# A change to a kernel

A Trainium2 kernel in raw Bass. Each change is traced through the code before it is run; then its result is given, and at the end why.

## The inputs

From the reference program:

~~~python
kernel_name = 'mk_xattn_ffn_d1_seqx_r2_a729a8'
~~~

The reference program's inputs, by name, type and shape:

~~~text
x: float32 [8, 1024, 512]
ctx_768: float32 [8, 64, 384]
L0_xattn_Wq: float32 [512, 512]
L0_xattn_bq: float32 [512]
L0_xattn_Wk: float32 [384, 512]
L0_xattn_bk: float32 [512]
L0_xattn_Wv: float32 [384, 512]
L0_xattn_bv: float32 [512]
L0_xattn_Wo: float32 [512, 512]
L0_xattn_bo: float32 [512]
L0_ffn_W1: float32 [512, 2048]
L0_ffn_b1: float32 [2048]
L0_ffn_quantum_phases: float32 [2048]
L0_ffn_quantum_weights_real: float32 [2048]
L0_ffn_quantum_weights_imag: float32 [2048]
L0_ffn_W2: float32 [2048, 512]
L0_ffn_b2: float32 [512]
~~~

## The kernel

This version passes the check below. Parts that the changes do not touch are left out, as marked.

~~~python
from contextlib import ExitStack
import math
import numpy as np
import concourse.bass as bass
from concourse import mybir
F32 = mybir.dt.float32
F32R = mybir.dt.float32r
I32 = mybir.dt.int32
ALU = mybir.AluOpType
ACT = mybir.ActivationFunctionType
AX_X = mybir.AxisListType.X
P = 128
BANKS, BANK = 8, 512
B, N, C = 8, 1024, 512
HEADS, KEYS, CK = 16, 64, 384
FF = 2048
D = C // HEADS
SCALE = float(D) ** -0.5
CLAMP = 10000.0
EPS = 1e-5
TOK = 512
TILES = B * N // TOK
TPB = N // TOK
NB = TOK // P
KC = C // P
KK = CK // P
HG = P // D
GROUPS = TILES * KC
GB = TPB * KC
SG = HG * KEYS
PAIRS = HG // 2
FC = FF // P
HALF1 = FC // 2
ROUND = 1.5 * 2.0 ** 23
TWO_PI = 2.0 * math.pi
SIN_SCALE = 6.283185
PI_DOWN = 3.1415925
PI_A = 6.28125
PI_B = float(np.float32(np.round((TWO_PI - PI_A) * 2.0 ** 20) / 2.0 ** 20))
PI_C = TWO_PI - PI_A - PI_B
LAG_A = 2
LAG_B = 3
SCORE_BUFS = 3
STAGE = 2
ACTS = LAG_B + 1
XBUFS = 2
O_BUFS = 7
M_STEP, U_STEP = 5, 7
STEPS_A = GROUPS + LAG_A + NB
LN_AT, LN_AT0 = 5, 2
LAST_AT = 12, 1
TURN_AFTER = 5
GUARDED = TILES - 2
CONSTS = 7
WARM = 30, 2
PAR_REDUCED = 19
S_BANKS = NB * SG // BANK
TURNED = 2
def ring(at):
    return 2 + at % 6
def step_at(i):
    return 5 * i + KC * (i > KC - 2)
def pt_bank(i, j):
    return ring(step_at(i) + j)
def q_bank(i):
    return ring(step_at(i - 1) + 2) if i else 5
def xt_bank(T, k):
    return XT0_BANKS[k] if T == 0 else ring(step_at(KC - 2) + 3 + k)
def y_bank(i):
    return ring(step_at(i) + 3) if i < GROUPS else LAST_Y_BANKS[i - GROUPS]
def o_bank(i):
    return ring(step_at(i) + 4 + KC * has_burst(i))
LAST_Y_BANKS = (5, 4, 7, 6, 5, 4)
XT0_BANKS = (3, 4, 6, 7)
K_BANKS, K_STEPS = (2, 3, 7, 5), (None, None, None, 1)
V_BANKS, V_STEPS = (2, 6, 2, 7), (0, 0, 1, 2)
K_SPLIT_STEPS = (None, None, 0, 1)
V_SPLIT_STEPS = (0, 1, 2, 3)
WO_STEPS = (3, 4, 5, 5)
WARM_BANK = 1
M_BANK = U_BANK = 4
Y2_BANK = NB
def has_burst(i):
    return i == KC - 2
def has_turned(i):
    return i % KC == KC - 2 and TURNED <= i // KC + 1 < TILES
def xattn_ffn(nc, x, ctxt, wq, bq, wk, bk, wv, bv, wo, bo, w1, b1, phases, w_real, w_imag,
# ... lines 88 to 92 left out
    with stack:
        def sem(name):
            return stack.enter_context(nc.semaphore(name))
        def sems(name, n):
            return [sem(f"{name}{i}") for i in range(n)]
        def sbuf(where, name, shape, dt=F32):
            return where.enter_context(nc.sbuf_tensor(name, shape, dt))
# ... lines 100 to 111 left out
        row_ok = sbuf(stack, "row_ok", [P, 1])
# ... lines 113 to 115 left out
        squares = sbuf(stack, "squares", [P, 2 * GROUPS])
        not_nan = sbuf(stack, "not_nan", [P, 2 * GROUPS])
# ... lines 118 to 139 left out
        EARLY = 2 * KC * C + KC * B * KEYS + 2 * KC * SG + 2 * 2 * TOK
# ... lines 141 to 143 left out
        prob = sbuf(pa, "prob", [P, SCORE_BUFS, NB * HG, KEYS])
# ... lines 145 to 163 left out
        res = sbuf(pa, "res", [P, NB, C])
# ... lines 165 to 168 left out
        inv = sbuf(pa, "inv", [P, 2, NB * HG])
# ... lines 170 to 191 left out
        psum = stack.enter_context(nc.psum_tensor("psum", [P, BANKS, BANK], F32))
# ... lines 193 to 204 left out
        vn_stored = sem("vn_stored")
        vbd_in = sems("vbd_in", PAIRS)
        bq_scaled = sem("bq_scaled")
        vm_psum, vm_done, vm_hi_done, vm_lo_done = (sem(n) for n in ("vm_psum", "vm_done", "vm_hi_done", "vm_lo_done"))
# ... lines 209 to 212 left out
        res_in, x1_stored = sems("res_in", NB), sems("x1_stored", NB)
# ... lines 214 to 224 left out
        s_psum, clip_done, square_done = sem("s_psum"), sem("clip_done"), sem("square_done")
        top_done, shift_done, exp_done = sem("top_done"), sem("shift_done"), sem("exp_done")
        total_done, inv_done, prob_done = sem("total_done"), sem("inv_done"), sem("prob_done")
        pt_psum, pt_hi_done, pt_lo_done = sem("pt_psum"), sem("pt_hi_done"), sem("pt_lo_done")
        o_psum, o_hi_done, o_lo_done = sem("o_psum"), sem("o_hi_done"), sem("o_lo_done")
        y_psum, y_done = sem("y_psum"), sem("y_done")
        nan_step, nan_psum, nan_count = (sem(n) for n in ("nan_step", "nan_psum", "nan_count"))
# ... lines 232 to 243 left out
        FFN_CHUNKS = len(ffn_chunks)
        w1_split = {f: SPLIT0 + n + 1 for n, (kind, f) in enumerate(ffn_chunks) if kind == "w1"}
        w2_split = {f: SPLIT0 + n + 1 for n, (kind, f) in enumerate(ffn_chunks) if kind == "w2"}
        def chunk_source(n):
            kind, f = ffn_chunks[n]
            return w1[f] if kind == "w1" else w2[f * P:(f + 1) * P, :]
        def as_chunk(n, row):
            return row.rearrange("p (k m) -> p k m", m=P) if ffn_chunks[n][0] == "w1" else row
        def chunk_home(n):
            kind, f = ffn_chunks[n]
            if kind == "w2":
                return w2_hi[:, f, :], w2_lo[:, f, :]
            return (w1a_hi[:, f], w1a_lo[:, f]) if f < HALF1 else (w1b_hi[:, f - HALF1], w1b_lo[:, f - HALF1])
        def later_chunks(j):
            return range(min(HALF1 + STAGE * j, FFN_CHUNKS), min(HALF1 + STAGE * (j + 1), FFN_CHUNKS))
        def x_loads(T):
            return 16 * ((T + 1) // XBUFS - (T >= TILES and T % XBUFS == 0))
        def normalised(T):
            return x_sb[T % XBUFS] if T < TILES else xn
        def stats_blocks(i):
            if i < 2:
                return i + 1, range(NB)
            t, n = divmod(i, KC)
            return t + 2, half_blocks(n) if t and n < 2 and t + 2 < TILES else range(0)
        def scaled_tile(i):
            T = i // KC + 2
            return 1 if i == 1 else T if i % KC == KC - 1 and T < TILES else None
        def by_pair(row):
            return row.rearrange("p (g c) -> p g c", g=2)
        def half_blocks(part):
            return range(part * NB // 2, (part + 1) * NB // 2)
        SQ = 32
        xn_squares = xn[:].rearrange("p n c -> p (n c)").rearrange("p (q n j) -> p n q j", n=NB, j=SQ)
        to_turn = xn[:].rearrange("p n c -> p (n c)").rearrange("p (k b h x) -> p h k b x", k=KC, b=NB, h=2)
        def turn_place(t, half):
            return stage[:].rearrange("p s c -> p (s c)") if t else turned_early[:, half, :]
        def turned(t, half):
            return turn_place(t, half).rearrange("p (b k x) -> p k b x", b=NB, k=KC)
        def squares_out(t, half):
            return turn_place(t, half).rearrange("p (b y) -> p b y", b=NB)
# ... lines 284 to 288 left out
        def rows_to_turn(T, half):
            return x_sb[T % XBUFS][:, 2 * half:2 * half + 2, :].rearrange("p n (k b j) -> p k b n j", k=KC, b=NB)
        def kt_turned(half):
            return kt_squares[:, half * 2 * C:(half + 1) * 2 * C].rearrange("p (b k n j) -> p k b n j", b=NB, k=KC, n=2)
        def kt_squares_out(half):
            return kt_squares[:, half * 2 * C:(half + 1) * 2 * C].rearrange("p (b y) -> p b y", b=NB)
        def x_flat(T):
            return x_sb[T % XBUFS][:].rearrange("p n c -> p (n c)")
        def x_squares_in(T, half):
            return x_flat(T).rearrange("p (q h x) -> p h q x", q=KC * NB, h=2)[:, half]
        def x_channels(T, k):
            return x_flat(T).rearrange("p (a k n i) -> p k n a i", k=KC, a=NB, i=SQ)[:, k]
        def by_square(tokens):
            return tokens.rearrange("p (n a i) -> p n a i", n=NB, a=NB)
        def ln_at(t):
            return LN_AT if t else LN_AT0
        def turn_at(t, half):
            return ln_at(t) + TURN_AFTER + (2 if t else 1) * half
        block = stack.enter_context(nc.Block())
        @block.sync
        def _(sp):
            def load_chunk(n):
                if n >= STAGE:
                    sp.wait_ge(w_lo_done, SPLIT0 + n - STAGE + 1)
                sp.dma_start(as_chunk(n, stage[:, n % STAGE, :]), chunk_source(n)).then_inc(stage_in[n % STAGE], 16)
            def load_x(t):
                if t >= XBUFS:
                    sp.wait_ge(xt_lo_done, KC * (t - XBUFS + 1))
                sp.dma_start(x_sb[t % XBUFS][:], x_rows[t]).then_inc(x_in[t % XBUFS], 16)
            def carry_squares(T):
                for half in range(2):
                    sp.wait_ge(a_turned, 2 * (T - TURNED) + half + 1)
                    if T > TURNED:
                        sp.wait_ge(a_back[half], 16 * (T - TURNED))
                    for a in range(NB):
                        sp.dma_start(moved_out[half, a], kt_squares_out(half)[a * SQ:(a + 1) * SQ])\
                            .then_inc(a_moved[half], 16)
                for half in range(2):
                    sp.wait_ge(a_moved[half], 16 * NB * (T - TURNED + 1))
                    sp.dma_start(x_squares_in(T, half), moved_in[half]).then_inc(a_back[half], 16)
            def store_keys(g):
                sp.wait_ge(kt_lo_done, g + 1)
                sp.dma_start(k_dram[:, g], kt[:, g % 2].bitcast(F32)).then_inc(kt_stored[g], 16)
            def place_first_keys(g):
                sp.wait_ge(kt_lo_done, g + 1)
                sp.wait_ge(kbd_zeroed, 1)
                for h in range(HG):
                    rows, cols = slice(h * D, (h + 1) * D), slice(h * KEYS, (h + 1) * KEYS)
                    sp.dma_start(kbd[rows, g, :, cols].bitcast(F32), kt[rows, g % 2, :, 0:KEYS].bitcast(F32))\
                        .then_inc(kbd_first[g], 16)
            def place_keys(b, pair):
                groups = slice(2 * pair, 2 * pair + 2)
                if b == 1:
                    for g in range(2 * pair, 2 * pair + 2):
                        sp.wait_ge(kt_stored[g], 16)
                sp.wait_ge(s_psum, S_BANKS * (b * GB - KC + 2 * pair + 2))
                for h in range(HG):
                    rows, cols = slice(h * D, (h + 1) * D), slice(h * KEYS, (h + 1) * KEYS)
                    sp.dma_start(kbd[rows, groups, :, cols].bitcast(F32),
                                 k_dram[rows, groups, :, b * KEYS:(b + 1) * KEYS]).then_inc(kbd_in[pair], 16)
            def store_values(n):
                sp.wait_ge(vn_lo_done, n + 1)
                sp.dma_start(v_dram[2 * n:2 * n + 2].rearrange("b k g s c -> (b k) g s c"), v_parts[:].bitcast(F32))\
                    .then_inc(vn_stored, 16)
            def place_values(b, pair):
                if b == 0:
                    sp.wait_ge(vbd_zeroed, 1)
                    sp.wait_ge(vn_stored, 16)
                else:
                    sp.wait_ge(o_psum, b * GB - KC + 2 * pair + 2)
                    sp.wait_ge(vn_stored, 16 * (b // 2 + 1))
                for half in range(2):
                    places = vbd[half * KEYS:(half + 1) * KEYS, pair].bitcast(F32).rearrange("p s g (j c) -> p (s g j) c", j=PAIRS)
                    cols = slice(half * D, (half + 1) * D)
                    values = v_dram[b][:, pair].rearrange("k s (q c) -> k (s q) c", c=2 * D)
                    sp.dma_start(places[:, :, cols], values[:, :, cols]).then_inc(vbd_in[pair], 16)
# ... lines 365 to 372 left out
            for k in range(KC):
                sp.dma_start(res[:, k, :], wo[k * P:(k + 1) * P, :]).then_inc(wo_in[k], 16)
            place_first_keys(0)
            load_x(1)
# ... lines 377 to 392 left out
            for n in range(2, B // 2):
                store_values(n)
            carry_squares(TURNED)
            sp.wait_ge(w_lo_done, 2 * KC)
            for blk in range(NB):
                sp.dma_start(res[:, blk, :], x_rows[0][:, blk, :]).then_inc(res_in[blk], 16)
            for n in range(TILES * NB):
                t, blk = divmod(n, NB)
                b, T = n // GB + 1, n // NB + 3
                if blk == NB - 1 and T < TILES:
                    carry_squares(T)
                if b < B:
                    if n % GB == 0:
                        place_keys(b, 0)
                    if n % GB == 2:
                        place_keys(b, 1)
                    if n == 2:
                        sp.wait_ge(u_done, 1)
                        sp.dma_start(u_dram, u_sb[:]).then_inc(u_stored, 16)
                    if n % GB == 3:
                        place_values(b, 0)
                    if n % GB == 5:
                        place_values(b, 1)
                sp.wait_ge(y_done, n + 1)
                sp.dma_start(x1_rows[t][:, blk, :], res[:, blk, :]).then_inc(x1_stored[blk], 16)
                if 0 < n < TILES * NB - NB + 1:
                    t1, blk1 = divmod(n + NB - 1, NB)
                    sp.wait_ge(x1_stored[blk1], 16 * t1)
                    sp.dma_start(res[:, blk1, :], x_rows[t1][:, blk1, :]).then_inc(res_in[blk1], 16)
                if blk == 1 and t + 4 < TILES:
                    load_x(t + 4)
                if blk == NB - 1 and t < HALF1:
                    load_chunk(STAGE + t)
                if n == NB * GUARDED + 1:
                    sp.wait_ge(guard_done, 1)
                    sp.wait_ge(xt_lo_done, KC * TILES)
                    for blk1 in range(NB):
                        sp.dma_start(x_sb[0][:, blk1, :], x1_rows[0][:, blk1, :]).then_inc(x1_in[blk1], 16)
                    sp.dma_start(x_sb[1][:], x1_rows[1]).then_inc(x_in[1], 16)
            sp.wait_ge(s_psum, S_BANKS * GROUPS)
            sp.dma_start(b2_row[:], b2.partition_broadcast(P)).then_inc(b2_in, 16)
            def store_squares(t, half):
                sp.wait_ge(turn_done, 2 * t + half + 1)
                if t:
                    sp.wait_ge(turned_in[half], 16 * t)
                for a in range(NB):
                    sp.dma_start(moved_out[half, a], squares_out(t, half)[a * SQ:(a + 1) * SQ])\
                        .then_inc(moved[half], 16)
# ... lines 441 to 469 left out
        def _(pool):
# ... lines 471 to 478 left out
            pool.wait_ge(const_ready, 4)
            pool.memset(pick[:], 1.0 / KEYS).then_inc(const_ready, 1)
            for half in range(2):
                pool.wait_ge(const_ready, 5 + half)
                pool.memset(pick[half * KEYS:(half + 1) * KEYS, 1 - half:2 - half], 0.0).then_inc(const_ready, 1)
            pool.wait_ge(const_ready, CONSTS)
            pool.memset(vbd[:].bitcast(F32), 0.0).then_inc(vbd_zeroed, 1)
            def rsqrt(T):
                pool.wait_ge(eps_done, T + 1)
                if T >= 2:
                    pool.wait_ge(xn_done, T - 1)
                pool.tensor_tensor(rstd[:, T % 2, :], var_eps[:, T % 2, :], minus_half[:], ALU.pow)\
                    .then_inc(rstd_done, 1)
            def values_to_lo(n):
                pool.wait_ge(vn_hi_done, n + 1)
                pool.tensor_tensor(v_parts[:, :, 1, :], by_pair(v_sb[:, n, :]), v_parts[:, :, 0, :].bitcast(F32), ALU.subtract)\
                    .then_inc(vn_lo_done, 1)
            def q_to_lo(i):
                pool.wait_ge(q_hi_done, i + 1)
                pool.tensor_tensor(q_lo[:, i % 2, :], q_full[:], q_hi[:, i % 2, :].bitcast(F32), ALU.subtract)\
                    .then_inc(q_lo_done, 1)
            def add_output_bias(t, n):
                tile = x_sb[t % XBUFS]
                if t:
                    pool.wait_ge(x_in[t % XBUFS], x_loads(TILES + t))
                else:
                    pool.wait_ge(x1_in[n], 16)
                if t == 0 and n == 0:
                    pool.wait_ge(bo_in, 16)
                pool.tensor_tensor(tile[:, n, :], tile[:, n, :], bo_row[:], ALU.add).then_inc(x1_whole, 1)
            def add_last_bias(t, n):
                tile = x_sb[t % XBUFS]
                pool.wait_ge(xn_done, TILES + t + 1)
                pool.wait_ge(x1_whole, NB * t + n + 1)
                if t == 0 and n == 0:
                    pool.wait_ge(b2_in, 16)
                pool.tensor_tensor(tile[:, n, :], tile[:, n, :], b2_row[:], ALU.add).then_inc(x_biased, 1)
            rsqrt(0)
            def reduce_phase(dst, src, tmp, part, done):
                pool.tensor_scalar(tmp, src, 1.0 / TWO_PI, ROUND, ALU.mult, ALU.add).then_inc(par_step, 1)
                pool.wait_ge(par_step, done + 1)
                pool.tensor_scalar(tmp, tmp, ROUND, None, ALU.subtract).then_inc(par_step, 1)
                pool.wait_ge(par_step, done + 2)
                for n, two_pi_part in enumerate((PI_A, PI_B, PI_C)):
                    pool.tensor_scalar(part, tmp, -two_pi_part, None, ALU.mult).then_inc(par_step, 1)
                    pool.wait_ge(par_step, done + 3 + 2 * n)
                    pool.tensor_tensor(dst, dst if n else src, part, ALU.add).then_inc(par_step, 1)
                    pool.wait_ge(par_step, done + 4 + 2 * n)
            pool.wait_ge(par_in, 64)
            reduce_phase(red[:, 1, :], par[:, 0, :], red[:, 0, :], red[:, 5, :], 0)
            pool.tensor_scalar(red[:, 2, :], red[:, 1, :], math.pi / 2, None, ALU.add).then_inc(par_step, 1)
            pool.wait_ge(par_step, 9)
            reduce_phase(red[:, 7, :], red[:, 2, :], red[:, 0, :], red[:, 5, :], 9)
            pool.tensor_scalar(red[:, 3, :], red[:, 1, :], PI_DOWN, -PI_DOWN, ALU.min, ALU.max).then_inc(par_step, 1)
            pool.tensor_scalar(red[:, 4, :], red[:, 7, :], PI_DOWN, -PI_DOWN, ALU.min, ALU.max).then_inc(par_step, 1)
            pool.wait_ge(par_step, PAR_REDUCED)
            pool.tensor_scalar(red[:, 6, :], par[:, 3, :], 0.1, None, ALU.mult).then_inc(par_step, 1)
            pool.wait_ge(par_step, PAR_REDUCED + 1)
            pool.tensor_tensor(red[:, 2, :], red[:, 6, :], red[:, 1, :], ALU.add).then_inc(par_step, 1)
            pool.wait_ge(par_step, PAR_REDUCED + 2)
            pool.tensor_scalar(u_shift[:], red[:, 2, :], 1.0 / TWO_PI, None, ALU.mult).then_inc(par_step, 1)
            for i in range(GROUPS + 1):
                if i:
                    rows = prob[:, (i - 1) % SCORE_BUFS]
                    pool.wait_ge(exp_done, i)
                    if i >= 2:
                        pool.wait_ge(total_done, i - 1)
                    pool.tensor_tensor(halves[:], rows[:, :, 0:KEYS // 2], rows[:, :, KEYS // 2:KEYS], ALU.add)\
                        .then_inc(halves_done, 1)
                if i - 1 in V_SPLIT_STEPS:
                    values_to_lo(V_SPLIT_STEPS.index(i - 1))
                if scaled_tile(i):
                    rsqrt(scaled_tile(i))
                if i:
                    pool.wait_ge(inv_done, i)
                    rows = prob[:, (i - 1) % SCORE_BUFS]
                    pool.tensor_tensor(rows, rows, inv[:, (i - 1) % 2, :].unsqueeze(2)
                                       .to_broadcast([P, NB * HG, KEYS]), ALU.mult).then_inc(prob_done, 1)
                if i < GROUPS:
                    pool.wait_ge(top_done, i + 1)
                    rows = prob[:, i % SCORE_BUFS]
                    pool.tensor_tensor(rows, rows, top[:, i % 2, :].unsqueeze(2).to_broadcast([P, NB * HG, KEYS]),
                                       ALU.subtract).then_inc(shift_done, 1)
                if i + 1 < GROUPS:
                    q_to_lo(i + 1)
            pool.wait_ge(nan_count, 1)
            count = pool.alloc_register("rows_without_nan")
            pool.reg_load(count, ok_count[0:1, 0:1])
            def uniform(n, rows, tile, u_row, b):
                if n:
                    pool.wait_ge(fix_out, 16 * n)
                pool.dma_start(tile, rows(x_rows)).then_inc(fix_in, 16)
                pool.dma_start(u_row, u_dram[b].partition_broadcast(P)).then_inc(fix_in, 16)
                pool.wait_ge(fix_in, 32 * (n + 1))
                pool.tensor_tensor(tile, tile, u_row.unsqueeze(1).to_broadcast([P, tile.shape[1], C]), ALU.add)\
                    .then_inc(fix_add, 1)
                pool.wait_ge(fix_add, n + 1)
                pool.dma_start(rows(x1_rows), tile).then_inc(fix_out, 16)
            with pool.If_ne(count, P):
                pool.wait_ge(xt_lo_done, KC * TILES)
# ... lines 579 to 619 left out
        def _(act):
            act.dma_start(bq_sb[:], bq).then_inc(bq_in, 16)
            act.dma_start(bk_sb[:], bk).then_inc(bk_in, 16)
            for n, vector in enumerate((phases, w_real, w_imag, b1)):
                act.dma_start(par[:, n, :], vector).then_inc(par_in, 16)
            def split_hi(n):
                act.wait_ge(stage_in[n % STAGE], 16 * (n // STAGE + 1))
                act.activation(chunk_home(n)[0], as_chunk(n, stage[:, n % STAGE, :]), ACT.Copy).then_inc(w_hi_done, 1)
            def xt_to_hi(T, k, bank):
                act.wait_ge(xt_psum, min(T, TURNED) * KC + k + 1)
                act.activation(xt_hi[:, k, :], psum[:, bank, :], ACT.Copy).then_inc(xt_hi_done, 1)
            def layer_rows(T, blocks):
                if 0 < T < TILES:
                    act.wait_ge(x_in[T % XBUFS], x_loads(T))
                act.wait_ge(shift_rows_done, T + 1)
                if T == TILES:
                    act.wait_ge(s_psum, S_BANKS * GROUPS)
                if T == TILES + 1:
                    act.wait_ge(xt_psum, KC * (TURNED + 1))
                if T > TILES + 1:
                    act.wait_ge(xt_lo_done, KC * T)
                for n in blocks:
                    rows, to = x_sb[T % XBUFS][:, n, :], normalised(T)[:, n, :]
                    if T > TILES:
                        rows, to = rows.rearrange("p (q j) -> p q j", j=SQ), xn_squares[:, n]
                    last = act.activation(to, rows, ACT.Identity, bias=shift_rows[:, T % 2, n:n + 1],
                                          scale=rstd[:, T % 2, n:n + 1])
                last.then_inc(xn_done if NB - 1 in blocks or T == 0 else xn_half, 1)
            def q_to_hi(i):
                act.wait_ge(q_psum, i + 1)
                if i == 0:
                    act.wait_ge(bq_scaled, 1)
                else:
                    act.wait_ge(q_lo_done, i)
                act.activation(q_full[:], psum[:, q_bank(i), :], ACT.Identity, bias=bq_sb[:, i % KC:i % KC + 1])\
                    .then_inc(q_full_done, 1)
                if i >= 2:
                    act.wait_ge(s_psum, S_BANKS * (i - 1))
                act.wait_ge(q_full_done, i + 1)
                act.activation(q_hi[:, i % 2, :], q_full[:], ACT.Copy).then_inc(q_hi_done, 1)
            def values_to_hi(n):
                act.wait_ge(vn_done, n + 1)
                if n:
                    act.wait_ge(vn_stored, 16 * n)
                act.activation(v_parts[:, :, 0, :], by_pair(v_sb[:, n, :]), ACT.Copy).then_inc(vn_hi_done, 1)
            act.wait_ge(bq_in, 16)
# ... lines 666 to 671 left out
            def weights_to_hi(hi, raw, raw_in):
                act.wait_ge(raw_in, 16)
                for k in range(KK):
                    act.activation(hi[:, k, :], raw[:, k, :], ACT.Copy).then_inc(kv_hi_done, 1)
            def keys_to_hi(g):
                act.wait_ge(kt_psum, g + 1)
                if g == 0:
                    act.wait_ge(bk_in, 16)
                if g >= 2:
                    act.wait_ge(kt_stored[g - 2], 16)
                    act.wait_ge(kbd_first[g - 2], 16 * HG)
                act.activation(kt[:, g % 2, 0, :], psum[:, K_BANKS[g], :], ACT.Identity, bias=bk_sb[:, g:g + 1])\
                    .then_inc(kt_hi_done, 1)
# ... lines 685 to 691 left out
                    keys_to_hi(0)
            weights_to_hi(wv_hi, wv_sb, vw_in)
            keys_to_hi(1)
            q_to_hi(0)
            for i in range(GROUPS + LAG_A):
                t, g = divmod(i, KC)
                late = i - LAG_A
                if g == 0 and TURNED <= t + 1 < TILES:
                    layer_rows(t + 1, range(NB))
                if i < GROUPS:
                    for half in range(S_BANKS):
                        act.wait_ge(clip_done, S_BANKS * i + half + 1)
                        scores = psum[:, half, :]
                        act.activation(scores, scores, ACT.Square,
                                       accum_out=squares[:, S_BANKS * i + half:S_BANKS * i + half + 1])\
                            .then_inc(square_done, 1)
                if late >= 0:
                    for j in range(PAIRS):
                        act.wait_ge(pt_psum, late * PAIRS + j + 1)
# ... lines 711 to 715 left out
                if i < GROUPS:
                    act.wait_ge(shift_done, i + 1)
                    rows = prob[:, i % SCORE_BUFS]
                    act.activation(rows, rows, ACT.Exp).then_inc(exp_done, 1)
                if i in K_SPLIT_STEPS:
                    keys_to_hi(K_SPLIT_STEPS.index(i))
# ... lines 722 to 727 left out
                if has_turned(i):
                    act.wait_ge(q_psum, KC * (t + 1))
                    for half in range(2):
                        act.wait_ge(a_back[half], 16 * (t + 2 - TURNED))
                    for k in range(KC):
                        act.activation(by_square(xt_hi[:, k, :]), x_channels(t + 1, k), ACT.Copy).then_inc(xt_hi_done, 1)
                if i == M_STEP + 1:
                    act.wait_ge(vm_done, 1)
                    act.activation(vm_hi, v_mean[:].unsqueeze(2).to_broadcast([P, KC, P // B, B]), ACT.Copy)\
                        .then_inc(vm_hi_done, 1)
                if g == KC - 1 and 1 <= t <= HALF1:
                    if t == 1:
                        act.wait_ge(vm_psum, 1)
                        act.wait_ge(vn_stored, 16 * (B // 2))
                    split_hi(t - 1)
                if late >= 0:
                    act.wait_ge(o_psum, late + 1)
                    if late == O_BUFS - 1:
                        act.wait_ge(u_psum, 1)
                    if late >= O_BUFS:
                        act.wait_ge(y_psum, NB * ((late - O_BUFS) // KC + 1))
                    act.activation(o_hi[:, late % O_BUFS, :], psum[:, o_bank(i), :], ACT.Copy).then_inc(o_hi_done, 1)
                if i in V_SPLIT_STEPS:
                    values_to_hi(V_SPLIT_STEPS.index(i))
                for k in range(KC):
                    if WO_STEPS[k] == i + 1:
                        act.wait_ge(wo_in[k], 16)
                        act.activation(wo_hi[:, k, :], res[:, k, :], ACT.Copy).then_inc(w_hi_done, 1)
            act.wait_ge(par_step, PAR_REDUCED + 3)
            act.activation(red[:, 5, :], red[:, 3, :], ACT.Sin)
# ... lines 758 to 762 left out
            def finish(j):
                act.wait_ge(frac_done, j + 1)
                act.activation(frac[:, j % 2, :], frac[:, j % 2, :], ACT.Sin, scale=SIN_SCALE).then_inc(sin_done, 1)
                act.wait_ge(wave_done, j + 1)
                if j >= ACTS:
                    act.wait_ge(f_psum, j - ACTS + 1)
                act.activation(act_hi[:, j % ACTS, :], hid[:, j % 2, :], ACT.Relu).then_inc(act_hi_done, 1)
# ... lines 770 to 798 left out
        def _(dve):
            def layer_stats(T, blocks):
                if T and T != TILES:
                    dve.wait_ge(x_in[T % XBUFS], x_loads(T))
                if T >= 2:
                    dve.wait_ge(shift_rows_done, T - 1)
                for n in blocks:
                    if T >= TILES:
                        dve.wait_ge(x1_whole, NB * (T - TILES) + n + 1)
                    if T == 0:
                        dve.wait_ge(x0_in[n], 16)
                    dve.bn_stats(stats[:, T % 2, n, :], x_sb[T % XBUFS][:, n, :]).then_inc(stats_raw, 1)
                if NB - 1 in blocks:
                    dve.wait_ge(stats_raw, NB * (T + 1))
                    for n in range(NB):
                        last = dve.bn_aggr(mv[:, T % 2, n, :], stats[:, T % 2, n, :])
                    last.then_inc(stats_done, 1)
                    dve.wait_ge(stats_done, T + 1)
                    dve.tensor_scalar(var_eps[:, T % 2, :], mv[:, T % 2, :, 1], EPS, None, ALU.add)\
                        .then_inc(eps_done, 1)
            def layer_shift(T):
                dve.wait_ge(rstd_done, T + 1)
                dve.scalar_tensor_tensor(out=shift_rows[:, T % 2, :], in0=mv[:, T % 2, :, 0], scalar=-1.0,
                                         in1=rstd[:, T % 2, :], op0=ALU.mult, op1=ALU.mult)\
                    .then_inc(shift_rows_done, 1)
            def xt_to_lo(T, k, bank):
                dve.wait_ge(xt_hi_done, T * KC + k + 1)
                dve.tensor_tensor(xt_lo[:, k, :], psum[:, bank, :], xt_hi[:, k, :].bitcast(F32), ALU.subtract)\
                    .then_inc(xt_lo_done, 1)
            def turn_rows(T, half):
                dve.wait_ge(xn_done, T + 1)
                if T == TURNED:
                    for g in range(2, KC):
                        dve.wait_ge(kt_stored[g], 16)
                        dve.wait_ge(kbd_first[g], 16 * HG)
                else:
                    dve.wait_ge(a_moved[half], 16 * NB * (T - TURNED))
                dve.transpose(kt_turned(half), rows_to_turn(T, half)).then_inc(a_turned, 1)
            def split_lo(n):
                hi, lo = chunk_home(n)
                dve.wait_ge(w_hi_done, SPLIT0 + n + 1)
                for half in range(2):
                    if ffn_chunks[n] == ("w2", FC - 4 + 2 * half):
                        dve.wait_ge(moved[half], 16 * NB)
                dve.scalar_tensor_tensor(out=lo, in0=as_chunk(n, stage[:, n % STAGE, :]), scalar=1.0,
                                         in1=hi.bitcast(F32), op0=ALU.mult, op1=ALU.subtract).then_inc(w_lo_done, 1)
            w_re, w_im = par[:, 1, :], par[:, 2, :]
            dve.memset(kbd[:].bitcast(F32), 0.0).then_inc(kbd_zeroed, 1)
# ... lines 847 to 857 left out
            def keys_to_lo(g):
                dve.wait_ge(kt_hi_done, g + 1)
                dve.scalar_tensor_tensor(out=kt[:, g % 2, 1, :], in0=psum[:, K_BANKS[g], :], scalar=bk_sb[:, g:g + 1],
                                         in1=kt[:, g % 2, 0, :].bitcast(F32), op0=ALU.add, op1=ALU.subtract)\
                    .then_inc(kt_lo_done, 1)
            def values_rows(n):
                dve.wait_ge(vn_psum, n + 1)
                if n == 0:
                    dve.wait_ge(bv_row_in, 16)
                dve.tensor_tensor(v_sb[:, n, :], psum[:, V_BANKS[n], :], bv_row[:], ALU.add).then_inc(vn_done, 1)
            def weights_to_lo(lo, raw, hi, done):
                for k in range(KK):
                    dve.wait_ge(kv_hi_done, done + k + 1)
                    dve.tensor_tensor(lo[:, k, :], raw[:, k, :], hi[:, k, :].bitcast(F32), ALU.subtract)\
                        .then_inc(kv_lo_done, 1)
# ... lines 873 to 876 left out
                dve.scalar_tensor_tensor(out=wq_lo[:, k, :], in0=wq_raw[:, k * C:(k + 1) * C], scalar=SCALE,
                                         in1=wq_hi[:, k, :].bitcast(F32), op0=ALU.mult, op1=ALU.subtract)\
                    .then_inc(w_lo_done, 1)
                if k == 1:
                    keys_to_lo(0)
            weights_to_lo(wv_lo, wv_sb, wv_hi, KK)
            keys_to_lo(1)
            dve.wait_ge(q_hi_done, 1)
            dve.tensor_tensor(q_lo[:, 0, :], q_full[:], q_hi[:, 0, :].bitcast(F32), ALU.subtract).then_inc(q_lo_done, 1)
            for i in range(STEPS_A):
                t, g = divmod(i, KC)
                late = i - LAG_A
                if 1 <= late <= GROUPS:
                    dve.wait_ge(o_hi_done, late)
                    slot = (late - 1) % O_BUFS
                    dve.tensor_tensor(o_lo[:, slot, :], psum[:, o_bank(i - 1), :], o_hi[:, slot, :].bitcast(F32),
                                      ALU.subtract).then_inc(o_lo_done, 1)
                if 1 <= i <= GROUPS:
                    dve.wait_ge(halves_done, i)
                    if i >= 3:
                        dve.wait_ge(prob_done, i - 2)
                    dve.reduce_sum(total[:, (i - 1) % 2, :], halves[:], AX_X).then_inc(total_done, 1)
                    dve.wait_ge(total_done, i)
                    dve.reciprocal(inv[:, (i - 1) % 2, :], total[:, (i - 1) % 2, :]).then_inc(inv_done, 1)
                if i == GROUPS:
                    dve.wait_ge(square_done, S_BANKS * GROUPS)
                    dve.tensor_tensor(not_nan[:], squares[:], squares[:], ALU.is_equal).then_inc(nan_step, 1)
                    dve.wait_ge(nan_step, 1)
                    dve.tensor_reduce(row_ok[:], not_nan[:], AX_X, ALU.min).then_inc(nan_step, 1)
                if i < GROUPS:
                    if i >= SCORE_BUFS:
                        dve.wait_ge(pt_psum, PAIRS * (i - SCORE_BUFS + 1))
                    for half in range(S_BANKS):
                        rows = NB * HG // S_BANKS
                        dve.wait_ge(s_psum, S_BANKS * i + half + 1)
                        dve.tensor_scalar(prob[:, i % SCORE_BUFS, half * rows:(half + 1) * rows, :]
                                          .rearrange("p h k -> p (h k)"), psum[:, half, :], CLAMP, -CLAMP,
                                          ALU.min, ALU.max).then_inc(clip_done, 1)
                    dve.wait_ge(clip_done, S_BANKS * (i + 1))
                    if i >= 2:
                        dve.wait_ge(shift_done, i - 1)
                    dve.reduce_max(top[:, i % 2, :], prob[:, i % SCORE_BUFS], AX_X).then_inc(top_done, 1)
                if scaled_tile(i):
                    layer_shift(scaled_tile(i))
                if g == 1 and TURNED <= t + 1 < TILES:
                    turn_rows(t + 1, 1)
                if 0 <= late < GROUPS:
                    for j in range(PAIRS):
                        dve.wait_ge(pt_hi_done, late * PAIRS + j + 1)
                        dve.tensor_tensor(pt_lo[:, j, :], psum[:, pt_bank(i, j), :], pt_hi[:, j, :].bitcast(F32),
                                          ALU.subtract).then_inc(pt_lo_done, 1)
                if i < GROUPS:
                    T, blocks = stats_blocks(i)
                    if len(blocks):
                        layer_stats(T, blocks)
                if has_burst(i):
                    for k in range(KC):
                        xt_to_lo(t + 1, k, xt_bank(t + 1, k))
                if g == 0 and TURNED <= t + 1 < TILES:
                    turn_rows(t + 1, 0)
                if has_turned(i):
# ... lines 938 to 952 left out
                if i == M_STEP:
                    dve.wait_ge(vm_psum, 1)
                    dve.tensor_copy(v_mean[:].rearrange("p k b -> p (k b)"), psum[:, M_BANK, 0:KC * B])\
                        .then_inc(vm_done, 1)
# ... lines 957 to 962 left out
                    dve.tensor_copy(u_sb[:], psum[0:B, U_BANK, :]).then_inc(u_done, 1)
                if g == KC - 1 and 1 <= t <= HALF1:
                    split_lo(t - 1)
                if i == GROUPS:
                    dve.wait_ge(nan_psum, 1)
                    dve.tensor_copy(ok_count[:], psum[0:1, 0, 0:1]).then_inc(nan_count, 1)
                if i == STEPS_A - 3:
                    layer_stats(TILES, range(NB))
                    layer_shift(TILES)
                n = i - LAG_A - KC
                if n == TILES * NB - 1:
                    for k in range(KC):
                        xt_to_lo(TILES, k, k)
                if 0 <= n < TILES * NB:
                    dve.wait_ge(res_in[n % NB], 16 * (n // NB + 1))
                    dve.wait_ge(y_psum, n + 1)
                    dve.tensor_tensor(res[:, n % NB, :], psum[:, y_bank(i), :], res[:, n % NB, :], ALU.add)\
                        .then_inc(y_done, 1)
            def residual(t):
                tile = x_sb[t % XBUFS]
                for n in range(NB):
                    dve.wait_ge(x_biased, NB * t + n + 1)
                    if n < NB - 1:
                        dve.wait_ge(rows_psum, (NB - 1) * t + n + 1)
                    else:
                        dve.wait_ge(f_psum, FC * (t + 1))
                    dve.tensor_tensor(tile[:, n, :], psum[:, Y2_BANK + n, :], tile[:, n, :], ALU.add)\
                        .then_inc(y2_done, 1)
            def finish(j):
                f = j % FC
                dve.wait_ge(sin_done, j + 1)
                dve.wait_ge(hid_done, j + 1)
                dve.scalar_tensor_tensor(out=hid[:, j % 2, :], in0=frac[:, j % 2, :], scalar=gain[:, f:f + 1],
                                         in1=hid[:, j % 2, :], op0=ALU.mult, op1=ALU.add).then_inc(wave_done, 1)
                dve.wait_ge(act_hi_done, j + 1)
                dve.scalar_tensor_tensor(out=act_lo[:, j % ACTS, :], in0=hid[:, j % 2, :], scalar=0.0,
                                         in1=act_hi[:, j % ACTS, :].bitcast(F32), op0=ALU.max, op1=ALU.subtract)\
                    .then_inc(act_lo_done, 1)
            dve.wait_ge(par_sin, 1)
            dve.wait_ge(par_step, PAR_REDUCED + 3)
            dve.scalar_tensor_tensor(out=red[:, 0, :], in0=red[:, 6, :], scalar=1.0, in1=w_re, op0=ALU.mult,
                                     op1=ALU.mult).then_inc(par_step, 1)
            dve.scalar_tensor_tensor(out=red[:, 2, :], in0=red[:, 5, :], scalar=1.0, in1=w_im, op0=ALU.mult,
                                     op1=ALU.mult).then_inc(par_step, 1)
            dve.wait_ge(par_step, PAR_REDUCED + 5)
            dve.scalar_tensor_tensor(out=red[:, 0, :], in0=red[:, 0, :], scalar=1.0, in1=red[:, 2, :], op0=ALU.mult,
                                     op1=ALU.add).then_inc(par_step, 1)
            dve.wait_ge(par_step, PAR_REDUCED + 6)
            dve.scalar_tensor_tensor(out=gain[:], in0=red[:, 0, :], scalar=0.1, in1=w_im, op0=ALU.mult,
                                     op1=ALU.mult).then_inc(par_step, 1)
            dve.wait_ge(par_step, PAR_REDUCED + 7)
            for j in range(TILES * FC):
# ... lines 1015 to 1056 left out
            def product(o, stationary, moving, first=True, last=True):
                (a_hi, a_lo), (b_hi, b_lo) = stationary, moving
                pe.matmul(o, a_hi, b_hi, start=first, stop=False)
                pe.matmul(o, a_hi, b_lo, start=False, stop=False)
                return pe.matmul(o, a_lo, b_hi, start=False, stop=last)
            def transposes(T, k, bank):
                for blk in range(NB):
                    m = pe.transpose(psum[:, bank, blk * P:(blk + 1) * P],
                                     normalised(T)[:, blk, k * P:(k + 1) * P], ident[:])
                m.then_inc(xt_psum, 1)
            def queries(i):
                t, g = divmod(i, KC)
                for k in range(KC):
                    if g == 0:
                        pe.wait_ge(xt_lo_done, t * KC + k + 1)
                    if i == 0:
                        pe.wait_ge(w_lo_done, k + 1)
                    cols = slice(g * P, (g + 1) * P)
                    m = product(psum[:, q_bank(i), :], (wq_hi[:, k, cols], wq_lo[:, k, cols]),
                                (xt_hi[:, k, :], xt_lo[:, k, :]), k == 0, k == KC - 1)
                m.then_inc(q_psum, 1)
            def keys(g):
                cols = slice(g * P, (g + 1) * P)
                for k in range(KK):
                    if g == 0:
                        pe.wait_ge(ctxt_lo_done, k + 1)
                        pe.wait_ge(kv_lo_done, k + 1)
                    m = product(psum[:, K_BANKS[g], :], (wk_hi[:, k, cols], wk_lo[:, k, cols]),
                                (ctxt_hi[:, k, :], ctxt_lo[:, k, :]), k == 0, k == KK - 1)
                m.then_inc(kt_psum, 1)
            def values(n):
                rows = slice(n * P, (n + 1) * P)
                for k in range(KK):
                    m = product(psum[:, V_BANKS[n], :], (ctxt_hi[:, k, rows], ctxt_lo[:, k, rows]),
                                (wv_hi[:, k, :], wv_lo[:, k, :]), k == 0, k == KK - 1)
                m.then_inc(vn_psum, 1)
            def warm(n):
                for _ in range(n):
                    pe.matmul(psum[:, WARM_BANK, :], kbd[:, 0, 0, 0:P], kbd[:, 1],
                              start=True, stop=True)
# ... lines 1097 to 1273 left out
def kernel(x, ctx_768, L0_xattn_Wq, L0_xattn_bq, L0_xattn_Wk, L0_xattn_bk, L0_xattn_Wv, L0_xattn_bv, L0_xattn_Wo,
# ... lines 1275 to 1278 left out
    def by_channel(v):
        return np.asarray(v).reshape(-1, P).T
# ... lines 1281 to 1290 left out
    for name, a in laid_out.items():
        a = np.ascontiguousarray(a)
        arrays[f"in_{name}"] = a
        args.append(nc.dram_tensor(f"in_{name}", a.shape, mybir.dt.from_np(a.dtype), kind="ExternalInput").ap())
    out = nc.dram_tensor("out", (B, N, C), F32, kind="ExternalOutput").ap()
    x1_dram = nc.dram_tensor("x1_dram", (B * N, C), F32, kind="Internal").ap()
    v_dram = nc.dram_tensor("v_dram", (B, KEYS, 2, 2, 2 * P), F32, kind="Internal").ap()
    k_dram = nc.dram_tensor("k_dram", (P, KC, 2, B * KEYS), F32, kind="Internal").ap()
    u_dram = nc.dram_tensor("u_dram", (B, C), F32, kind="Internal").ap()
    turn_dram = nc.dram_tensor("turn_dram", (2, NB, P // NB, NB, 2 * C // NB), F32, kind="Internal").ap()
# ... lines 1301 to 1304 left out
~~~

## The check

Each version is built for the chip and then run in the instruction-level simulator with its race detector on. The run must end, and the outputs must be finite and agree with the reference within bounds. A version can fail by a data race, a semaphore race, a deadlock, NaN or inf, wrong values, a read of memory that it has not written, or a refusal by the build. The simulator fills memory that was never written with NaN and refuses most reads of bytes that still belong to an earlier tile.

## Change 1, to the kernel above

~~~diff
--- before.py
+++ after.py
@@ -399,6 +399,8 @@
             for n in range(TILES * NB):
                 t, blk = divmod(n, NB)
                 b, T = n // GB + 1, n // NB + 3
+                if blk == 1 and t + 4 < TILES:
+                    load_x(t + 4)
                 if blk == NB - 1 and T < TILES:
                     carry_squares(T)
                 if b < B:
@@ -419,8 +421,6 @@
                     t1, blk1 = divmod(n + NB - 1, NB)
                     sp.wait_ge(x1_stored[blk1], 16 * t1)
                     sp.dma_start(res[:, blk1, :], x_rows[t1][:, blk1, :]).then_inc(res_in[blk1], 16)
-                if blk == 1 and t + 4 < TILES:
-                    load_x(t + 4)
                 if blk == NB - 1 and t < HALF1:
                     load_chunk(STAGE + t)
                 if n == NB * GUARDED + 1:
@@ -537,6 +537,12 @@
             pool.tensor_tensor(red[:, 2, :], red[:, 6, :], red[:, 1, :], ALU.add).then_inc(par_step, 1)
             pool.wait_ge(par_step, PAR_REDUCED + 2)
             pool.tensor_scalar(u_shift[:], red[:, 2, :], 1.0 / TWO_PI, None, ALU.mult).then_inc(par_step, 1)
+            def scale_rows(i):
+                if i:
+                    pool.wait_ge(inv_done, i)
+                    rows = prob[:, (i - 1) % SCORE_BUFS]
+                    pool.tensor_tensor(rows, rows, inv[:, (i - 1) % 2, :].unsqueeze(2)
+                                       .to_broadcast([P, NB * HG, KEYS]), ALU.mult).then_inc(prob_done, 1)
             for i in range(GROUPS + 1):
                 if i:
                     rows = prob[:, (i - 1) % SCORE_BUFS]
@@ -549,11 +555,8 @@
                     values_to_lo(V_SPLIT_STEPS.index(i - 1))
                 if scaled_tile(i):
                     rsqrt(scaled_tile(i))
-                if i:
-                    pool.wait_ge(inv_done, i)
-                    rows = prob[:, (i - 1) % SCORE_BUFS]
-                    pool.tensor_tensor(rows, rows, inv[:, (i - 1) % 2, :].unsqueeze(2)
-                                       .to_broadcast([P, NB * HG, KEYS]), ALU.mult).then_inc(prob_done, 1)
+                if not has_turned(i - 1):
+                    scale_rows(i)
                 if i < GROUPS:
                     pool.wait_ge(top_done, i + 1)
                     rows = prob[:, i % SCORE_BUFS]
@@ -561,6 +564,8 @@
                                        ALU.subtract).then_inc(shift_done, 1)
                 if i + 1 < GROUPS:
                     q_to_lo(i + 1)
+                if has_turned(i - 1):
+                    scale_rows(i)
             pool.wait_ge(nan_count, 1)
             count = pool.alloc_register("rows_without_nan")
             pool.reg_load(count, ok_count[0:1, 0:1])
@@ -698,6 +703,8 @@
                 late = i - LAG_A
                 if g == 0 and TURNED <= t + 1 < TILES:
                     layer_rows(t + 1, range(NB))
+                if g == KC - 1 and 2 <= t <= HALF1:
+                    split_hi(t - 1)
                 if i < GROUPS:
                     for half in range(S_BANKS):
                         act.wait_ge(clip_done, S_BANKS * i + half + 1)
@@ -735,11 +742,10 @@
                     act.wait_ge(vm_done, 1)
                     act.activation(vm_hi, v_mean[:].unsqueeze(2).to_broadcast([P, KC, P // B, B]), ACT.Copy)\
                         .then_inc(vm_hi_done, 1)
-                if g == KC - 1 and 1 <= t <= HALF1:
-                    if t == 1:
-                        act.wait_ge(vm_psum, 1)
-                        act.wait_ge(vn_stored, 16 * (B // 2))
-                    split_hi(t - 1)
+                if i == 2 * KC - 1:
+                    act.wait_ge(vm_psum, 1)
+                    act.wait_ge(vn_stored, 16 * (B // 2))
+                    split_hi(0)
                 if late >= 0:
                     act.wait_ge(o_psum, late + 1)
                     if late == O_BUFS - 1:
@@ -883,14 +889,14 @@
             keys_to_lo(1)
             dve.wait_ge(q_hi_done, 1)
             dve.tensor_tensor(q_lo[:, 0, :], q_full[:], q_hi[:, 0, :].bitcast(F32), ALU.subtract).then_inc(q_lo_done, 1)
-            for i in range(STEPS_A):
-                t, g = divmod(i, KC)
+            def o_to_lo(i):
                 late = i - LAG_A
                 if 1 <= late <= GROUPS:
                     dve.wait_ge(o_hi_done, late)
                     slot = (late - 1) % O_BUFS
                     dve.tensor_tensor(o_lo[:, slot, :], psum[:, o_bank(i - 1), :], o_hi[:, slot, :].bitcast(F32),
                                       ALU.subtract).then_inc(o_lo_done, 1)
+            def sum_and_inverse(i):
                 if 1 <= i <= GROUPS:
                     dve.wait_ge(halves_done, i)
                     if i >= 3:
@@ -898,11 +904,7 @@
                     dve.reduce_sum(total[:, (i - 1) % 2, :], halves[:], AX_X).then_inc(total_done, 1)
                     dve.wait_ge(total_done, i)
                     dve.reciprocal(inv[:, (i - 1) % 2, :], total[:, (i - 1) % 2, :]).then_inc(inv_done, 1)
-                if i == GROUPS:
-                    dve.wait_ge(square_done, S_BANKS * GROUPS)
-                    dve.tensor_tensor(not_nan[:], squares[:], squares[:], ALU.is_equal).then_inc(nan_step, 1)
-                    dve.wait_ge(nan_step, 1)
-                    dve.tensor_reduce(row_ok[:], not_nan[:], AX_X, ALU.min).then_inc(nan_step, 1)
+            def clip_scores(i):
                 if i < GROUPS:
                     if i >= SCORE_BUFS:
                         dve.wait_ge(pt_psum, PAIRS * (i - SCORE_BUFS + 1))
@@ -912,19 +914,50 @@
                         dve.tensor_scalar(prob[:, i % SCORE_BUFS, half * rows:(half + 1) * rows, :]
                                           .rearrange("p h k -> p (h k)"), psum[:, half, :], CLAMP, -CLAMP,
                                           ALU.min, ALU.max).then_inc(clip_done, 1)
+            def top_of_scores(i):
+                if i < GROUPS:
                     dve.wait_ge(clip_done, S_BANKS * (i + 1))
                     if i >= 2:
                         dve.wait_ge(shift_done, i - 1)
                     dve.reduce_max(top[:, i % 2, :], prob[:, i % SCORE_BUFS], AX_X).then_inc(top_done, 1)
-                if scaled_tile(i):
-                    layer_shift(scaled_tile(i))
-                if g == 1 and TURNED <= t + 1 < TILES:
-                    turn_rows(t + 1, 1)
+            def pt_to_lo(i):
+                late = i - LAG_A
                 if 0 <= late < GROUPS:
                     for j in range(PAIRS):
                         dve.wait_ge(pt_hi_done, late * PAIRS + j + 1)
                         dve.tensor_tensor(pt_lo[:, j, :], psum[:, pt_bank(i, j), :], pt_hi[:, j, :].bitcast(F32),
                                           ALU.subtract).then_inc(pt_lo_done, 1)
+            def output_row(i):
+                n = i - LAG_A - KC
+                if 0 <= n < TILES * NB:
+                    dve.wait_ge(res_in[n % NB], 16 * (n // NB + 1))
+                    dve.wait_ge(y_psum, n + 1)
+                    dve.tensor_tensor(res[:, n % NB, :], psum[:, y_bank(i), :], res[:, n % NB, :], ALU.add)\
+                        .then_inc(y_done, 1)
+            for i in range(STEPS_A):
+                t, g = divmod(i, KC)
+                if has_turned(i - 1):
+                    clip_scores(i)
+                    o_to_lo(i)
+                    top_of_scores(i)
+                    pt_to_lo(i)
+                    output_row(i - 1)
+                    sum_and_inverse(i)
+                else:
+                    o_to_lo(i)
+                    sum_and_inverse(i)
+                    if i == GROUPS:
+                        dve.wait_ge(square_done, S_BANKS * GROUPS)
+                        dve.tensor_tensor(not_nan[:], squares[:], squares[:], ALU.is_equal).then_inc(nan_step, 1)
+                        dve.wait_ge(nan_step, 1)
+                        dve.tensor_reduce(row_ok[:], not_nan[:], AX_X, ALU.min).then_inc(nan_step, 1)
+                    clip_scores(i)
+                    top_of_scores(i)
+                    if scaled_tile(i):
+                        layer_shift(scaled_tile(i))
+                    if g == 1 and TURNED <= t + 1 < TILES:
+                        turn_rows(t + 1, 1)
+                    pt_to_lo(i)
                 if i < GROUPS:
                     T, blocks = stats_blocks(i)
                     if len(blocks):
@@ -969,15 +1002,11 @@
                 if i == STEPS_A - 3:
                     layer_stats(TILES, range(NB))
                     layer_shift(TILES)
-                n = i - LAG_A - KC
-                if n == TILES * NB - 1:
+                if i == STEPS_A - 1:
                     for k in range(KC):
                         xt_to_lo(TILES, k, k)
-                if 0 <= n < TILES * NB:
-                    dve.wait_ge(res_in[n % NB], 16 * (n // NB + 1))
-                    dve.wait_ge(y_psum, n + 1)
-                    dve.tensor_tensor(res[:, n % NB, :], psum[:, y_bank(i), :], res[:, n % NB, :], ALU.add)\
-                        .then_inc(y_done, 1)
+                if not has_turned(i):
+                    output_row(i)
             def residual(t):
                 tile = x_sb[t % XBUFS]
                 for n in range(NB):
~~~

### Trace

1. The diff, hunk by hunk.
 - SP: `load_x(t + 4)` moves to the top of the `blk == 1` iteration. Touches `x_sb`, `x_in`, `xt_lo_done`.
 - Pool: new `scale_rows(i)`, called after the shift and `q_to_lo` when `has_turned(i - 1)`. Touches `prob`, `inv`, `inv_done`, `prob_done`.
 - ACT: `split_hi(t - 1)` for t = 2..8 moves to the start of the step; `split_hi(0)` stays at i = 7 with its two waits. Touches `stage`, `w_hi_done`.
 - DVE: the step is cut into `o_to_lo`, `sum_and_inverse`, `clip_scores`, `top_of_scores`, `pt_to_lo`, `output_row`. A new branch on `has_turned(i - 1)` reorders them, and `output_row(i)` is deferred when `has_turned(i)`. Touches `o_lo`, `total`, `inv`, `prob`, `top`, `pt_lo`, `res`, the ring banks, and in the else branch `layer_shift` and `turn_rows`.
 - DVE tail: `xt_to_lo(TILES, k, k)` is now under `i == STEPS_A - 1`.

2. Constants. TILES = 16, KC = 4, GROUPS = 64, NB = 4, GB = 8, S_BANKS = 2, PAIRS = 2, STEPS_A = 64 + 2 + 4 = 70. `has_turned(i)` needs i % 4 == 2 and 2 <= i//4 + 1 < 16, so i = 6, 10, ..., 58. The new DVE branch is taken at i = 7, 11, ..., 59.

3. Does the earlier `load_x` make SP wait on something behind itself? Its wait is `xt_lo_done >= KC * (t + 3)`. At n = 1 (t = 0) that is 12, tile 2, whose low parts come in DVE step 6. SP iteration n = 0 already needed `y_done >= 1`, now given in DVE step 7. For a middle trip, t = 3, n = 13: the wait is 24, tile 5, step 18, while n = 12 needed `y_done` 13 from step 19. The last is t = 11, n = 45: 56, tile 13, step 50, before step 51. The slot wait travels with the load, so the overwrite remains ordered and SP is not held by it.

4. Can the delayed `scale_rows` block Pool? At i = 7 Pool does halves(7), rsqrt(3), then waits `top_done >= 8`, then `q_hi_done >= 9`, then `inv_done >= 7`. DVE step 7 gives top before `sum_and_inverse(7)`. That sum needs `halves_done >= 7`, issued already, and `prob_done >= 5`, also done. `pt_to_lo(7)` handles group 5, whose probabilities are counted by `prob_done` 6 from Pool trip 6. At i = 8 halves needs `total_done >= 7`, given in DVE step 7. Slot (7 - 1) % 2 = 0 of `inv` is next written in step 9, which waits `prob_done >= 7`. These orders close.

5. Does the moved `split_hi` find its data? At i = 11 it handles chunk 1, and `stage_in[1] >= 16` is still waited for. At i = 15 chunk 2 needs `stage_in[0] >= 32`; SP issues it at n = 3 after `y_done` 4 of DVE step 9. At i = 35 chunk 7 is issued by `load_chunk` at n = 23, after step 29. The removed `vm_psum` and `vn_stored` waits remain at i = 7, earlier on the same queue. No cycle arises here.

6. Is `output_row` indexed properly when deferred? `output_row(6)` at step 7 gives n = 0 and `y_bank(6)`, the same bank as before. At step 59 it gives n = 52 for i = 58. Every n from 0 to 63 occurs once, in order. `xt_to_lo(TILES, ...)` at i = 69 matches n = 63 as before.

7. Ring bank reuse: y of step 6 sits at position 5*6 + 4 + 3 = 37, bank ring(37) = 3; o of step 7 sits at 5*7 + 4 + 4 = 43, also bank 3. Previously `output_row(6)` preceded `pt_to_lo(7)`; now it follows. Whether TensorE waits on `y_done` before o of step 7 is in lines left out, so this stays open and carries no verdict.

8. Is everything from the old step present in the new branch? The old step did, in order: o low part, sum, NaN test at i == GROUPS, clip, top, `if scaled_tile(i): layer_shift(scaled_tile(i))`, `turn_rows(t + 1, 1)` at g == 1, pt low part.
 - The NaN test at i = 64 is in the else branch, since 63 % 4 = 3 and `has_turned(63)` is false. Kept.
 - `turn_rows` at g == 1 never meets i % 4 == 3. Kept.
 - `layer_shift`: `scaled_tile(i)` returns T when i % KC == KC - 1 and T = i//4 + 2 < 16. That is i = 3 (T = 2), 7 (T = 3), 11 (T = 4), ..., 55 (T = 15). At i = 3 `has_turned(2)` is false (2//4 + 1 = 1), so it runs. At i = 7 `has_turned(6)` is true, and the new branch has only `clip_scores`, `o_to_lo`, `top_of_scores`, `pt_to_lo`, `output_row`, `sum_and_inverse`. `layer_shift(3)` is not called there.

9. Could another printed call supply it? The DVE step below the branch is unchanged apart from the tail. The only other printed call there is `layer_shift(TILES)` at i == STEPS_A - 3 = 67. The unchanged left-out lines served a version that already made this call at i = 7, and `layer_rows` expects exactly T + 1 increments, so they would not be a second source for tile 3. After tiles 0, 1 and 2, `shift_rows_done` is 3.

10. Who needs the fourth increment? ACT at i = 8 has g = 0, t = 2, and `TURNED <= 3 < TILES`, so it calls `layer_rows(3, range(NB))`. That waits `act.wait_ge(shift_rows_done, T + 1)`, a wait for 4. Its `x_in[1]` wait is for a load that tile 3's statistics also need, so it is no obstacle. ACT stops before the Square of group 8, before its pt copies and before Exp 8. `xn_done` stays at 3.

11. Can DVE pass and reach step 67? In step 8 it calls `turn_rows(3, 0)`, whose first line is `dve.wait_ge(xn_done, T + 1)`, a wait for 4. Even before it, `pt_to_lo(8)` needs `pt_hi_done >= 6 * PAIRS + 1 = 13`, given only by ACT's pt copies in its step 8. DVE waits on ACT, ACT waits on `shift_rows_done` from DVE, and step 67 is unreachable. SP then sits in `carry_squares(3)` or on `y_done`, and Pool on `exp_done` 9 at the latest.

12. Weighing. The missing `layer_shift` for tiles 3 to 15 blocks on every schedule from step 8. The bank question of step 7 precedes it in time but depends on unseen TensorE waits, so it is only possible. The SP, Pool and ACT moves trace clean. The forecast is a hang, with ACT and DVE waiting on each other around `shift_rows_done` = 3.

Verdict before the run: it deadlocks (chance of passing: 3 in 100).

### Result

The version deadlocked.

~~~text
DeadlockException: Deadlock detected!
simulate(): machine quiescent with 28 timeline(s) still parked — deadlock:
  core 0 I-12727: parked on SemWait { wait: SyncWait { sync_type: semaphore, id: 213, ant_name: Some("pt_lo_done"), wait_mode: sem_ge_imm, wait_value: Some(13), wait_reg: None }, receive_overhead_ns: 29 }
  core 0 I-1287: parked on SemWait { wait: SyncWait { sync_type: semaphore, id: 200, ant_name: Some("q_hi_done"), wait_mode: sem_ge_imm, wait_value: Some(10), wait_reg: None }, receive_overhead_ns: 35 }
  core 0 I-168: parked on SemWait { wait: SyncWait { sync_type: semaphore, id: 218, ant_name: Some("y_done"), wait_mode: sem_ge_imm, wait_value: Some(3), wait_reg: None }, receive_overhead_ns: 0 }
  core 0 I-3132: parked on SemWait { wait: SyncWait { sync_type: semaphore, id: 189, ant_name: Some("shift_rows_done"), wait_mode: sem_ge_imm, wait_value: Some(4), wait_reg: None }, receive_overhead_ns: 8 }
[cut]
~~~

## Trying a fix

Steps 8 to 11 found it: the message's `shift_rows_done` wait for 4 is `layer_rows(3, range(NB))`, short of the missing `layer_shift(3)`. The waits on `pt_lo_done` 13, `q_hi_done` 10 and `y_done` 3 are stalled behind it; the rest is cut. The new branch needs that call.

~~~diff
--- before.py
+++ after.py
@@ -944,4 +944,6 @@
                     output_row(i - 1)
                     sum_and_inverse(i)
+                    if scaled_tile(i):
+                        layer_shift(scaled_tile(i))
                 else:
                     o_to_lo(i)
~~~

Pool issues `rsqrt(3)` in trip 7 before it waits for `top_done` 8 or `inv_done` 7, so the restored call gets `rstd_done` 4 and gives ACT its fourth increment before step 8. The same holds up to tile 15; step 59 scales none. What remains is the bank 3 reuse of step 7: the stopped run reported no race there, which makes a pass likely, though later steps have not yet run. Chance of passing: 85 in 100.

The patched version passed the check.

The run confirms that the restored `layer_shift` removes the deadlock; no chip ran it. The patch cures the fault and gives up no part of the change. The call now follows `sum_and_inverse(i)`; by the printed code it could also stand directly after `top_of_scores(i)`, its place in the `else` branch. The stopped run had already reused bank 3, since ACT, parked in step 8, had passed its wait for `o_psum` 6 in step 7 and copied `o_bank(7)`; the TensorE lines that write the bank are left out; the patched run covers that reuse in full.

## Why change 1 failed

The rule comes from the code: each `layer_rows(T, ...)` needs its own increment from `layer_shift(T)`. Before the change one unbranched call under `if scaled_tile(i):` gave it for tiles 1 to 15. A chip would hang too: the Trainium skill's page on debugging hangs names an unsatisfiable semaphore wait as a cause. A chip was not run.

The trace in hindsight. The trace's forecast of a deadlock was right. Step 8 decided it by listing the old step's contents against the new branch; steps 9 and 10 carried it to the printed wait for 4.

Step 11 leaves SP one place too many: "SP then sits in `carry_squares(3)` or on `y_done`". That call comes at n = 3, and SP must first pass `y_done >= 3` at n = 2, so only `y_done` is possible, as printed.

Step 7 left open whether TensorE waits on `y_done` before reusing bank 3, in left-out lines. The patched version keeps `output_row(i - 1)` after `pt_to_lo(i)` and passed, so the simulator found no race there. The count of 3 in step 9 includes tile 0, whose call is left out; the printed wait for 4 agrees. Step 3 takes tile 2's low parts from a left-out block.

To carry over. When a loop body is split into two branches to reorder it, list every statement of the old body, evaluate its condition at the indices that take the new branch, and confirm that each one which can hold there still runs, above all those whose semaphore increments another engine counts.
